# A change to a kernel

A Trainium2 kernel in raw Bass. Each change is traced through the code before it is run; then its result is given, and at the end why.

## The inputs

From the reference program:

~~~python
kernel_name = 'mk_xattn_ffn_d4_seqx_r8_6072d8'
~~~

The reference program's inputs, by name, type and shape:

~~~text
x: float32 [4, 512, 128]
ctx_1024: float32 [4, 32, 128]
mask_B_ik0: int32 [4]
mask_Bx1xSxS2_bk1: bool [4, 1, 512, 32]
L0_xattn_Wq: float32 [128, 512]
L0_xattn_Wk: float32 [128, 512]
L0_xattn_Wv: float32 [128, 512]
L0_xattn_Wo: float32 [512, 128]
L0_xattn_bo: float32 [128]
L0_ffn_gate_w: float32 [8, 128]
L0_ffn_gate_b: float32 [8]
L0_ffn_expert_bias: float32 [8]
L0_ffn_w1: float32 [8, 128, 512]
L0_ffn_b1: float32 [8, 512]
L0_ffn_w2: float32 [8, 512, 128]
L0_ffn_b2: float32 [8, 128]
L1_xattn_Wq: float32 [128, 128]
L1_xattn_Wk: float32 [128, 128]
L1_xattn_Wv: float32 [128, 128]
L1_xattn_Wo: float32 [128, 128]
L1_ffn_gate: float32 [128, 16]
L1_ffn_W1: float32 [16, 128, 256]
L1_ffn_b1: float32 [16, 256]
L1_ffn_W2: float32 [16, 256, 128]
L1_ffn_b2: float32 [16, 128]
L2_xattn_Wq: float32 [128, 128]
L2_xattn_bq: float32 [128]
L2_xattn_Wk: float32 [128, 128]
L2_xattn_bk: float32 [128]
L2_xattn_Wv: float32 [128, 128]
L2_xattn_bv: float32 [128]
L2_xattn_Wo: float32 [128, 128]
L2_xattn_bo: float32 [128]
L2_ffn_fast_b: float32 [16, 16]
L2_ffn_w_fc: float32 [512, 128]
L2_ffn_w_proj: float32 [128, 512]
L2_ffn_u: float32 [512, 16]
L2_ffn_v: float32 [16, 128]
L2_ffn_gate: float32 []
L3_xattn_Wq: float32 [128, 128]
L3_xattn_Wk: float32 [128, 128]
L3_xattn_Wv: float32 [128, 128]
L3_xattn_Wo: float32 [128, 128]
L3_ffn_signatures_raw: float32 [64, 128]
L3_ffn_knot_values: float32 [8]
L3_ffn_temperature: float32 [1]
L3_ffn_compress_w1: float32 [128, 32]
L3_ffn_compress_b1: float32 [32]
L3_ffn_compress_w2: float32 [32, 2]
L3_ffn_compress_b2: float32 [2]
L3_ffn_spline_w1: float32 [64, 2, 16]
L3_ffn_spline_b1: float32 [64, 16]
L3_ffn_spline_w2: float32 [64, 16, 1]
L3_ffn_spline_b2: float32 [64, 1]
L3_ffn_directions: float32 [64, 128]
L3_ffn_norm_gamma: float32 [128]
L3_ffn_norm_beta: float32 [128]
L3_ffn_output_scale: float32 [1]
~~~

## The kernel

This version passes the check below. Parts that the changes do not touch are left out, as marked.

~~~python
from contextlib import ExitStack
import concourse.bass as bass
from concourse import mybir
F32 = mybir.dt.float32
F32R = mybir.dt.float32r
U8 = mybir.dt.uint8
I32 = mybir.dt.int32
ALU = mybir.AluOpType
ACT = mybir.ActivationFunctionType
AX_X = mybir.AxisListType.X
P = 128
B, S, D = 4, 512, 128
W = S // P
# ... lines 14 to 18 left out
EPS = 1e-5
# ... lines 20 to 23 left out
KNOTS = 8
CL, TPC = 8, 8
NT = CL * TPC
T = B * W
# ... lines 28 to 31 left out
GRID = 16
TAB = 4 * GRID + 1 + D
COMP = 32
def build(nc, A, out):
    ctx = ExitStack()
    with ctx:
        def sb(name, cols, parts=P, dt=F32):
            return ctx.enter_context(nc.sbuf_tensor(name, [parts, cols], dt))
        def sem(name):
            return ctx.enter_context(nc.semaphore(name))
        x = sb("x", B * S)
        bank = [ctx.enter_context(nc.psum_tensor(f"bank{i}", [P, 512], F32)) for i in range(8)]
        xT_ps, s_ps, e_ps, o_ps, y_ps = bank[0], bank[2:4], bank[4:6], [bank[6], bank[1]], bank[7]
        ident = sb("ident", P)
        ones = sb("ones", P)
        onerow = sb("onerow", P, parts=1)
# ... lines 48 to 54 stand in the diff
        rstd = sb("rstd", W)
        nmr = sb("nmr", W)
        xn = sb("xn", S)
        ctxT = sb("ctxT", B * SK)
        peT = sb("peT", SK)
        hcT = sb("hcT", B * SK)
        ctxR = sb("ctxR", B * P)
# ... lines 62 to 81 left out
        aB = {2: VW0, 4: VW0, 6: sb("aB6", B * 512)}
# ... lines 83 to 94 left out
        xnT_all = sb("xnT_all", B * S)
# ... lines 96 to 110 left out
        before = sb("before", 16 * 16)
# ... lines 112 to 121 left out
        slots = sb("slots", 3 * T, dt=I32)
        esc = A0[0:1, 0:64 * 16]
        es_f = sb("es_f", 64, parts=1)
        es = sb("es", 64, parts=1, dt=I32)
# ... lines 126 to 145 left out
        raw = sb("raw", NT)
        sgq = sb("sgq", 2 * NT)
        rhs7 = sb("rhs7", CL + NT)
        csum = sb("csum", 2 * CL)
        cw1 = sb("cw1", COMP)
        cb1 = sb("cb1", 1, parts=COMP)
        cw2 = sb("cw2", 2, parts=COMP)
        cb2 = sb("cb2", 2)
        table = sb("table", TAB, parts=NT)
        knots = sb("knots", KNOTS)
        dknots = sb("dknots", KNOTS)
# ... lines 157 to 164 stand in the diff
        h7 = e_sb[0:COMP, 0:2 * S]
        comp7 = sb("comp7", T * 2)
        par7 = kB[:, 0:T * (TAB - D)]
        g7, g7b = (kB[:, T * (TAB - D) + i * T * GRID:T * (TAB - D) + (i + 1) * T * GRID] for i in range(2))
        mag7 = sb("mag7", T)
        y7 = h_sb[:, 0:B * S]
        xb7 = h_sb[:, B * S:2 * B * S]
        xn7 = vZ[:, 0:B * S]
# ... lines 173 to 183 left out
        s_var = sem("s_var")
        s_rstd = sem("s_rstd")
        s_xn = sem("s_xn")
        s_xT = sem("s_xT")
        s_xnT = sem("s_xnT")
# ... lines 189 to 195 left out
        s_pw = sem("s_pw")
# ... lines 197 to 205 left out
        s_on = sem("s_on")
# ... lines 207 to 209 left out
        s_res = sem("s_res")
# ... lines 211 to 231 left out
        s_yb = sem("s_yb")
        s_ys = [sem(f"s_ys{r}") for r in range(2)]
        s_gat = [sem(f"s_gat{b}") for b in range(B)]
        s_gad = sem("s_gad")
        s_h5, s_r5, s_q5 = sem("s_h5"), sem("s_r5"), sem("s_q5")
        s_sc, s_hc7, s_hg7, s_cp7, s_cb7, s_th7 = (sem(n) for n in (
            "s_sc", "s_hc7", "s_hg7", "s_cp7", "s_cb7", "s_th7"))
# ... lines 239 to 244 stand in the diff
        def one_bank(b):
# ... lines 246 to 251 stand in the diff
        att_before = {2: 0, 4: 4, 6: 8}
        moe_before = {1: 0, 3: 4}
        tile_before = {1: 0, 3: SLOT_TILES[1]}
        gather_before = {1: 0, 3: 16 * T * TOPK[1]}
        landed = {1: 16 * W * TOPK[1], 3: 16 * W * (TOPK[1] + TOPK[3])}
        def norm_no(l, b):
            return {(5, 0): 19, (4, 3): 20}.get((l, b), 4 * l + b)
        NSL = max(SLOT_TILES.values())
        xbuf = nc.dram_tensor("xbuf", (NSL * P, D), F32, kind="Internal").ap()
        ybuf = nc.dram_tensor("ybuf", (NSL * P, D), F32, kind="Internal").ap()
        def groups(buf):
            return buf.rearrange("(g w p) f -> p g w f", w=GT, p=P)
# ... lines 264 to 266 left out
        def _(sp):
# ... lines 268 to 316 left out
            load(s_c7, cw1[:, :], A["L3_ffn_compress_w1"])
            load(s_c7, cb1[:, :], A["cb1"])
            load(s_c7, cw2[:, :], A["L3_ffn_compress_w2"])
            load(s_c7, cb2[:, :], rows(A["L3_ffn_compress_b2"]))
            load(s_c7, table[:, :], A["table"])
            load(s_c7, knots[:, :], rows(A["L3_ffn_knot_values"]))
            load(s_c7, temp[:, 0:1], rows(A["L3_ffn_temperature"]))
# ... lines 324 to 359 left out
            for b in range(B):
                sp.wait_ge(s_o7, b + 1)
                sp.dma_start(out[b].rearrange("(w p) f -> p w f", p=P),
                             tile_of(y7, b, S).rearrange("p (w f) -> p w f", w=W)).then_inc(s_out, 16)
            sp.wait_ge(s_out, 16 * B)
        @block.gpsimd
        def _(pool):
            nc.gpsimd.memset(mhalf[:, :], -0.5).then_inc(s_set, 1)
            nc.gpsimd.memset(onerow[:, :], 1.0).then_inc(s_set, 1)
            nc.gpsimd.memset(ones[:, :], 1.0).then_inc(s_res, 1)
# ... lines 370 to 372 left out
            nc.gpsimd.memset(zero[:, :], 0.0).then_inc(s_set, 1)
            nc.gpsimd.memset(gsel[:, :], 0.0).then_inc(s_set, 1)
            pool.wait_ge(s_set, 7)
            pool.wait_ge(s_res, 1)
            def power(n):
                pool.wait_ge(s_var, n + 1)
# ... lines 379 to 385 stand in the diff
                pool.wait_ge(s_slot, 1 if l == 1 else 2)
                pool.wait_ge(s_zero, loads["s_zero"])
                for k in range(TOPK[l]):
                    for t in range(T):
                        c = k * T + t
                        nc.gpsimd.indirect_dma_start(xbuf[0:SLOT_TILES[l] * P], bass.IndirectOffsetOnAxis(slots[:, c:c + 1], 0), tile_of(xn_all, t), None).then_inc(s_sc_x, 16)
# ... lines 392 to 397 left out
            def add_bo(b):
                pool.wait_ge(s_xn, norm_no(4, b) + 1)
                nc.gpsimd.tensor_tensor(tile_of(x, b, S).rearrange("p (w f) -> p w f", w=W),
                                        tile_of(x, b, S).rearrange("p (w f) -> p w f", w=W),
                                        bo4[:, :].unsqueeze(1).to_broadcast([P, W, D]), ALU.add).then_inc(s_bo, 1)
            for n in range(2 * B):
                power(n)
            for l in MOE:
# ... lines 406 to 419 left out
                else:
                    power(norm_no(5, 0))
                    power(norm_no(4, 3))
                    add_bo(B - 1)
                    for n in range(21, 24):
                        power(n)
            for n in range(24, 32):
                power(n)
            pool.wait_ge(s_c7, loads["s_c7"])
            for b in range(B):
                pool.wait_ge(s_res, 21)
# ... lines 431 to 439 stand in the diff
            def bn(n, src):
                for w in range(W):
                    v.bn_stats(stats[:, w * 6:w * 6 + 6], src(w))
                dve.drain()
                if n:
                    dve.wait_ge(s_rstd, n)
                for w in range(W):
                    v.bn_aggr(mv[:, 2 * w:2 * w + 2], stats[:, w * 6:w * 6 + 6])
                dve.drain()
                v.tensor_scalar_add(veps[:, :], mv[:, 1:2 * W:2], EPS).then_inc(s_var, 1)
            def stats_of(n, b):
                dve.drain()
                bn(n, lambda w: tile_of(x, b * W + w))
            def normed(n, b, dst=None):
                dve.wait_ge(s_rstd, n + 1)
                if n:
                    dve.wait_ge(s_xT, n)
                for w in range(W):
                    i = v.tensor_scalar(tile_of(xn if dst is None else dst, w), tile_of(x, b * W + w), mv[:, 2 * w:2 * w + 1],
                                        rstd[:, w:w + 1], ALU.subtract, ALU.mult)
# ... lines 460 to 463 left out
            def add_y(layer, b):
# ... lines 465 to 469 left out
                v.tensor_tensor(tile_of(x, b, S), tile_of(x, b, S), y[:, :], ALU.add).then_inc(s_res, 1)
# ... lines 471 to 473 left out
            v.tensor_tensor(hcT[:, :].rearrange("p (b j) -> p b j", b=B), ctxT[:, :].rearrange("p (b j) -> p b j", b=B),
                            peT[:, :].unsqueeze(1).to_broadcast([P, B, SK]), ALU.add)
            v.tensor_copy(ctxR[:, :].rearrange("p (b r j) -> p b r j", b=B, r=HC),
                          ctxT[:, :].rearrange("p (b j) -> p b j", b=B).unsqueeze(2).to_broadcast([P, B, HC, SK])).then_inc(s_hc, 1)
# ... lines 478 to 496 left out
            def prepare(l):
# ... lines 498 to 503 left out
                if l == 4:
                    v.tensor_reduce(wqs[:, 0:1], wq[l][:, :], AX_X, ALU.add)
                    dve.drain()
                    v.tensor_tensor(wqs[:, 1:2], bq[:, :], wqs[:, 0:1], ALU.subtract)
                    dve.drain()
                    v.tensor_scalar(wqs[:, 0:1], wqs[:, 1:2], 1.0 / D, None, ALU.mult)
                    dve.drain()
                    v.tensor_scalar(wq[l][:, :], wq[l][:, :], wqs[:, 0:1], None, ALU.add)
                for b in range(B):
                    v.tensor_tensor(kB[:, b * 512:(b + 1) * 512].rearrange("p (h j) -> p h j", h=H),
                                    kT[:, b * SK:(b + 1) * SK].unsqueeze(1).to_broadcast([P, H, SK]),
                                    mask16[:, :].unsqueeze(2).to_broadcast([P, H, SK]), ALU.mult).then_inc(s_kB, 1)
                dve.wait_ge(s_v, i_l + 1)
                vb = vB[l][:, :].rearrange("p (t c) -> p t c", c=VC)
                v.tensor_tensor(vb[:, :, 0:HC * DH].rearrange("p t (h d) -> p t h d", h=HC),
                                bank[1][:, :].rearrange("p (t h d) -> p t h d", h=HC, d=DH),
                                mask4[:, :].unsqueeze(1).unsqueeze(3).to_broadcast([P, B * 4, HC, DH]), ALU.mult)
                v.tensor_copy(vb[:, :, HC * DH:VC], mask4[:, :].unsqueeze(1).to_broadcast([P, B * 4, HC])).then_inc(s_vB, 1)
            def ternary(wt, s0, parts):
# ... lines 523 to 525 left out
                v.tensor_reduce(sc5[:, s0:s0 + parts], ab[:, :].rearrange("p (c f) -> p c f", c=parts), AX_X, ALU.add)
# ... lines 527 to 532 left out
                for c in range(parts):
                    k = s0 + c
                    v.tensor_scalar(ab[:, c * n:(c + 1) * n], wt[:, c * n:(c + 1) * n], sc5[:, 4 + k:5 + k], sc5[:, k:k + 1], ALU.is_gt, ALU.mult)
                    v.tensor_scalar(t5[:, c * n:(c + 1) * n], wt[:, c * n:(c + 1) * n], sc5[:, 8 + k:9 + k], sc5[:, k:k + 1], ALU.is_lt, ALU.mult)
                dve.drain()
                v.tensor_tensor(ab[:, :], ab[:, :], t5[:, :], ALU.subtract).then_inc(s_pv, 1)
# ... lines 539 to 554 left out
            def prepare7():
                dve.wait_ge(s_c7, loads["s_c7"])
                v.tensor_scalar(sgq[:, 0:NT], raw[:, :], 0.3, None, ALU.is_gt)
                v.tensor_scalar(sgq[:, NT:2 * NT], raw[:, :], -0.3, None, ALU.is_lt)
                dve.drain()
                v.tensor_tensor(sgq[:, 0:NT], sgq[:, 0:NT], sgq[:, NT:2 * NT], ALU.subtract)
                dve.drain()
                v.tensor_tensor(sgq[:, 0:NT], sgq[:, 0:NT], raw[:, :], ALU.subtract)
                dve.drain()
                sigs = rhs7[:, CL:CL + NT]
                v.tensor_tensor(sigs, raw[:, :], sgq[:, 0:NT], ALU.add)
# ... lines 566 to 581 left out
                v.tensor_scalar(temp[:, 1:2], temp[:, 0:1], -1.0, None, ALU.mult).then_inc(s_pv, 1)
            wide = [P, 32, KW]
            def w_scores(b):
# ... lines 585 to 588 left out
                v.tensor_tensor(tile_of(p0, b % 2, 256).rearrange("p (g j) -> p g j", j=KW), s,
                                m0[:, :].unsqueeze(2).to_broadcast(wide), ALU.subtract).then_inc(s_sub0, 1)
            def w_probs(b):
# ... lines 592 to 597 left out
                v.tensor_tensor(e, e, r0[:, :].unsqueeze(2).to_broadcast(wide), ALU.mult).then_inc(s_p0, 1)
# ... lines 599 to 619 left out
            def max_sub(l, t):
# ... lines 621 to 634 left out
                v.tensor_tensor(tile_of(e_sb, t % 2, 512).rearrange("p (h j) -> p h j", h=H), s,
                                m.unsqueeze(2).to_broadcast([P, H, SK]), ALU.subtract).then_inc(s_sub, 1)
            def normalise(l, p):
# ... lines 638 to 645 left out
                v.tensor_tensor(tile_of(on, p % 2, 2 * P).rearrange("p (c h d) -> p c h d", c=8, h=HC),
                                o[:, :, 0:HC * DH].rearrange("p c (h d) -> p c h d", h=HC),
                                r.unsqueeze(3).to_broadcast([P, 8, HC, DH]), ALU.mult).then_inc(s_on, 1)
            def period(l, t):
                if 0 <= t + 1 < T:
                    max_sub(l, t + 1)
                if t >= 3 and t % 2 and t < T + 3:
                    normalise(l, (t - 3) // 2)
                if l == 2 and t in (3, 7):
                    b = (t + 5) // W
                    add_experts(1, b)
                    stats_of(norm_no(2, b), b)
                if l == 4 and t in (2, 6, 10):
                    b = (t + 2) // W
                    add_experts(3, b)
                    stats_of(norm_no(4, b), b)
                if l == 6 and t == 1:
                    stats_of(norm_no(6, 3), 3)
                if t >= 8 and t % W == 0 and t < 8 + T:
                    b = t // W - 2
                    add_y(l, b)
                    stats_of(norm_no(l + 1, b), b)
            def first_largest(one, vals, n):
                w_ = [P, T, n]
                most, first = gred[:, 0:T], gred[:, T:2 * T]
                v.tensor_reduce(most, vals, AX_X, ALU.max)
                dve.drain()
                v.tensor_tensor(one, vals, most.unsqueeze(2).to_broadcast(w_), ALU.is_equal)
                dve.drain()
                v.tensor_tensor(one, one, desc[:, 16 - n:16].unsqueeze(1).to_broadcast(w_), ALU.mult)
                dve.drain()
                v.tensor_reduce(first, one, AX_X, ALU.max)
                dve.drain()
                v.tensor_tensor(one, one, first.unsqueeze(2).to_broadcast(w_), ALU.is_equal)
                dve.drain()
            def gating(l):
# ... lines 682 to 703 left out
                v.tensor_tensor(three(gv), logit, most.unsqueeze(2).to_broadcast(w_), ALU.subtract).then_inc(s_gsub, 1)
# ... lines 705 to 736 left out
                for k_ in range(3):
                    v.tensor_reduce(gk[:, k_ * T:(k_ + 1) * T], three(slot_of[k_]), AX_X, ALU.add)
                dve.drain()
            def route(l):
# ... lines 741 to 746 left out
                v.tensor_tensor(over, total.unsqueeze(2).to_broadcast([P, E, 16]), full[:, :].unsqueeze(1).to_broadcast([P, E, 16]), ALU.is_gt)
                dve.drain()
                v.tensor_reduce(ntile[:, 0:E], over, AX_X, ALU.add)
                dve.drain()
                earlier = cmp_[:, 0:E * E].rearrange("p (e f) -> p e f", e=E)
                v.tensor_tensor(earlier, ntile[:, 0:E].unsqueeze(1).to_broadcast([P, E, E]),
                                before[:, :].rearrange("p (e f) -> p e f", e=16)[:, 0:E, 0:E], ALU.mult)
                dve.drain()
                v.tensor_reduce(first[:, 0:E], earlier, AX_X, ALU.add)
                dve.drain()
                v.tensor_tensor(ends[:, 0:E], first[:, 0:E], ntile[:, 0:E], ALU.add)
                v.tensor_scalar(base[:, 0:E], first[:, 0:E], float(P), -1.0, ALU.mult, ALU.add)
                dve.drain()
                at = slot_at[:, 0:T * E].rearrange("p (t e) -> p t e", e=E)
                v.tensor_tensor(at, rank, base[:, 0:E].unsqueeze(1).to_broadcast([P, T, E]), ALU.add)
                past = esc[:, 0:NS * E].rearrange("p (s e) -> p s e", e=E)
                v.tensor_tensor(past, number[:, 0:NS].unsqueeze(2).to_broadcast([1, NS, E]), ends[0:1, 0:E].unsqueeze(1).to_broadcast([1, NS, E]), ALU.is_ge)
# ... lines 764 to 766 left out
                v.tensor_reduce(es_f[:, 0:NS], past, AX_X, ALU.add)
                dve.drain()
                for k in range(K):
                    v.tensor_reduce(slot_f[:, k * T:(k + 1) * T], slot_of[k][:, 0:T * E].rearrange("p (t e) -> p t e", e=E), AX_X, ALU.add)
                v.tensor_scalar(es_f[:, 0:NS], es_f[:, 0:NS], float(E - 1), None, ALU.min)
# ... lines 772 to 838 left out
            stats_of(norm_no(2, 1), 1)
            for t in range(-1, 21):
                period(2, t)
# ... lines 842 to 852 left out
            for t in range(-1, 18):
                period(4, t)
            squares(0)
            squares(1)
            period(4, 20)
            for b in range(2):
                add_y(5, b)
                stats_of(24 + b, b)
                squares(b + 2)
# ... lines 862 to 933 stand in the diff
            def half(buf, hf, n):
                return buf[:, hf * (T // 2) * n:(hf + 1) * (T // 2) * n].rearrange("p (w n) -> p w n", n=n)
            for hf in range(2):
                ws = slice(hf * T // 2, (hf + 1) * T // 2)
                wide = [P, T // 2, GRID]
                g, g2 = half(g7, hf, GRID), half(g7b, hf, GRID)
                dve.wait_ge(s_par, 4 * hf + 4)
                v.tensor_tensor(g, par[:, ws, 0:GRID], co[:, ws, 0:1].to_broadcast(wide), ALU.mult)
                v.tensor_tensor(g2, par[:, ws, GRID:2 * GRID], co[:, ws, 1:2].to_broadcast(wide), ALU.mult)
# ... lines 943 to 945 left out
                v.tensor_tensor(g, g, par[:, ws, 2 * GRID:3 * GRID], ALU.add)
                dve.drain()
                v.scalar_tensor_tensor(g, g, 0.0, par[:, ws, 3 * GRID:4 * GRID], ALU.max, ALU.mult)
                dve.drain()
                m = mag7[:, ws]
                v.tensor_reduce(m, g, AX_X, ALU.add)
                dve.drain()
                v.tensor_tensor(m, m, par[:, ws, 4 * GRID], ALU.add)
                dve.drain()
# ... lines 955 to 970 stand in the diff
                dve.wait_ge(s_xb, b + 1)
                v.tensor_tensor(y, y, tile_of(xb7, b, S), ALU.add).then_inc(s_o7, 1)
        @block.scalar
        def _(act):
            a = nc.scalar
            def copy_xT(n, dst):
                act.wait_ge(s_xT, n + 1)
                a.copy(dst, xT_ps[:, :]).then_inc(s_xnT, 1)
            def all_of(b):
                return tile_of(xnT_all, b, S)
            def w_exp(b):
                act.wait_ge(s_sub0, b + 1)
                p = tile_of(p0, b % 2, 256)
                a.activation(p, p, ACT.Exp, scale=DH0 ** -0.5).then_inc(s_exp0, 1)
            def w_copy(b):
                act.wait_ge(s_pP0, b + 1)
                a.copy(tile_of(pT0, b % 2, 512), e_ps[b % 2][0:64, :]).then_inc(s_pT0, 1)
# ... lines 988 to 1003 left out
            def normed(l, b):
                n = norm_no(l, b)
                act.wait_ge(s_rstd, n + 1)
                act.wait_ge(s_xT, n)
                dst = {3: tile_of(xn_all, b, S), 7: tile_of(xn7, b, S)}.get(l, xn)
                for w in range(W):
                    i = a.activation(tile_of(dst, w), tile_of(x, b * W + w), ACT.Identity, bias=nmr[:, w:w + 1], scale=rstd[:, w:w + 1])
                i.then_inc(s_xn, 1)
            def turned(l, b):
                n = norm_no(l, b)
                act.wait_ge(s_xT, n + 1)
                if l == 4:
                    a.activation(all_of(b), xT_ps[:, :], ACT.Identity, bias=ones[:, 0:1]).then_inc(s_xnT, 1)
                else:
                    a.copy(all_of(b), xT_ps[:, :]).then_inc(s_xnT, 1)
            def exp(l, t):
                act.wait_ge(s_sub, att_before[l] * W + t + 1)
                e = tile_of(e_sb, t % 2, 512)
                a.activation(e, e, ACT.Exp, scale=1.0 if l == 2 else DH ** -0.5).then_inc(s_exp, 1)
            def copy(l, t):
                act.wait_ge(s_e, att_before[l] * W + t + 1)
                a.copy(tile_of(eT, t % 2, 512), e_ps[t % 2][:, :]).then_inc(s_eT, 1)
            def copy_o(l, b):
                act.wait_ge(s_oP, att_before[l] + b + 1)
                a.copy(oT[:, :], y_ps[:, :]).then_inc(s_oT, 1)
            def copy_logits(b):
                act.wait_ge(s_g, B + b + 1)
                a.copy(lg3[:, b * 64:(b + 1) * 64], xT_ps[:, 0:64]).then_inc(s_lg, 1)
            def period(l, t):
                if l == 2 and t in (1, 5, 9):
                    turned(2, (t + 3) // W)
                if l == 6 and t == 4:
                    turned(6, 3)
                if t >= 11 and t % W == 3 and t < 11 + T and not (l == 4 and t == 11):
                    turned(l + 1, (t - 11) // W)
                if l == 4 and t == 10:
                    turned(5, 0)
                if l == 2 and t >= 13 and t % W == 1:
                    copy_logits((t - 13) // W)
                if 0 <= t < T:
                    copy(l, t)
                if 0 <= t + 1 < T:
                    exp(l, t + 1)
                if t >= 6 and t % W == 2 and t < 6 + T:
                    copy_o(l, (t - 6) // W)
                if l == 2 and t in (0, 4, 8):
                    normed(2, (t + 4) // W)
                if l == 4 and t in (2, 6, 10):
                    normed(4, (t + 2) // W)
                    turned(4, (t + 2) // W)
                if l == 6 and t == 2:
                    normed(6, 3)
                if t >= 9 and t % W == 1 and t < 9 + T:
                    normed(l + 1, (t - 9) // W)
            def prepare(l, stage):
                i_l = AL.index(l)
                if stage == 0:
# ... lines 1061 to 1063 left out
                    if l == 4:
                        a.activation(kT[:, :], bank[0][:, 0:P], ACT.Identity, bias=bk[:, 0:1]).then_inc(s_kT, 1)
                    else:
                        a.copy(kT[:, :], bank[0][:, 0:P]).then_inc(s_kT, 1)
                else:
                    b = stage - 1
                    act.wait_ge(s_a, 4 * i_l + b + 1)
                    a.copy(aB[l][:, b * 512:(b + 1) * 512], bank[b % 2][:, :]).then_inc(s_aB, 1)
            def moe(l):
                E, C = MOE[l]
                tb, R = tile_before[l], RING[l]
                def rows(s, u, early):
# ... lines 1076 to 1078 left out
                    a.copy(tile_of(xsT, u % 2), bank[4 + u % 2][:, 0:P]).then_inc(s_xc, 1)
                def relu(s, u, early):
# ... lines 1081 to 1083 left out
                    for c in range(C):
                        i = a.activation(hT[:, (u % 2) * 512 + c * P:(u % 2) * 512 + (c + 1) * P], bank[2 + u % 2][:, c * P:(c + 1) * P],
                                         ACT.Relu, bias=b1s[:, (u % R) * C + c:(u % R) * C + c + 1])
# ... lines 1087 to 1103 left out
            for t in range(-1, 26):
                period(2, t)
            act.wait_ge(s_gsub, 1)
            a.activation(gv[:, :], gv[:, :], ACT.Exp).then_inc(s_gexp, 1)
# ... lines 1108 to 1118 left out
            for t in range(-1, 18):
                period(4, t)
            relu5(0)
            for t in (18, 19):
                period(4, t)
            relu5(1)
            period(4, 21)
            relu5(2)
            period(4, 23)
            normed(6, 0)
            turned(6, 0)
            relu5(3)
            normed(6, 1)
            turned(6, 1)
# ... lines 1133 to 1152 stand in the diff
                for w in range(2 * b, 2 * b + 2):
# ... lines 1154 to 1159 stand in the diff
            pe.wait_ge(s_c0, loads["s_c0"])
            pe.wait_ge(s_hc, 1)
            for c in range(4):
                i = mm(tile_of(bank[0], c), tile_of(wk0, c), hcT[:, :], start=True, stop=True)
            i.then_inc(s_pp, 1)
            for c in range(4):
                i = mm(tile_of(bank[1], c), tile_of(wv0, c), hcT[:, :], start=True, stop=True)
            i.then_inc(s_pp, 1)
            pe.wait_ge(s_pv, 1)
            for g in range(2):
                r = 64 * g
                for c in range(4):
                    i = mm(tile_of(bank[2 + g], c), wq0T[r:r + 64, c * P:(c + 1) * P], kT0[r:r + 64, c * P:(c + 1) * P],
# ... lines 1173 to 1176 left out
            for t in range(B * W):
                for c in range(4):
                    i = mm(tile_of(bank[4 + t // 4], t % 4)[0:64], vz[:, c, t, :], tile_of(wo0, c), start=(c == 0), stop=(c == 3))
                if t % 4 == 3:
                    i.then_inc(s_pp, 1)
            def transposes(n, src=None):
                pe.wait_ge(s_xn, n + 1)
                if not (isinstance(n, int) and n == 0):
                    pe.wait_ge(s_xnT, n)
# ... lines 1186 to 1188 left out
            def bias_then(layer):
                if layer in bo_row:
                    mm(y_ps[:, :], onerow[0:1, :], bo_row[layer][0:1, :], start=True, stop=False, skip_group_check=True)
            def y_matmul(layer, w, lhsT, rhs, first=True, last=True):
                biased = layer in bo_row
                return mm(tile_of(y_ps, w), lhsT, rhs, start=(first and not biased), stop=last, skip_group_check=biased)
            def w_scores(b):
                pe.wait_ge(s_xnT, b + 1)
                for w in range(W):
                    i = mm(s_ps[b % 2][:, w * 64:(w + 1) * 64], tile_of(xnT_all, b * W + w), A0[:, (b * W + w) * 64:(b * W + w + 1) * 64], start=True, stop=True)
# ... lines 1199 to 1204 left out
            def w_out(b):
                pe.wait_ge(s_res, b + 1)
# ... lines 1207 to 1211 left out
            def logits(l, b):
                E = MOE[l][0]
                pe.wait_ge(s_xnT, 4 * l + b + 1)
                for w in range(W):
                    t = b * W + w
                    i = mm(bank[1][:, t * E:(t + 1) * E] if l == 1 else xT_ps[:, w * E:(w + 1) * E], tile_of(xnT_all, t), gw[l][:, :], start=True, stop=True)
# ... lines 1218 to 1244 left out
            def turn_x(l, b):
                n = norm_no(l, b)
                src = {3: tile_of(xn_all, b, S), 7: tile_of(xn7, b, S)}.get(l, xn)
                pe.wait_ge(s_xn, n + 1)
                pe.wait_ge(s_xnT, n)
# ... lines 1250 to 1254 left out
            def scores(l, t):
                g = att_before[l] * W + t
                if t % W == 0:
                    pe.wait_ge(s_xnT, norm_no(l, t // W) + 1)
                if t >= 2:
                    pe.wait_ge(s_sub, g - 1)
                mm(s_ps[t % 2][:, :], tile_of(xnT_all, t), aB[l][:, (t // W) * 512:(t // W + 1) * 512], start=True, stop=True).then_inc(s_s, 1)
# ... lines 1262 to 1266 left out
            def outputs(l, t):
                p, at = t // 2, (t % 2) * 4 * VC
                pe.wait_ge(s_eT, att_before[l] * W + t + 1)
                if p >= 2:
                    pe.wait_ge(s_on, att_before[l] * 2 + p - 1)
                elif l == 6:
                    pe.wait_ge(s_res, res_before[6] + p)
                for c in range(4):
                    i = mm(o_ps[p % 2][:, at + c * VC:at + (c + 1) * VC],
# ... lines 1276 to 1278 left out
            def o_turn(l, b):
                pe.wait_ge(s_on, att_before[l] * 2 + 2 * b + 2)
                pe.wait_ge(s_res, b + (res_before[l] + 1))
# ... lines 1282 to 1289 left out
            def period(l, t):
                late = l == 4 and t in (2, 6, 10)
                if 0 <= t + 2 < T and not late:
                    scores(l, t + 2)
                if t >= 6 and t % W == 2 and t < 6 + T:
                    o_turn(l, (t - 6) // W)
                if 0 <= t < T:
                    e_turn(l, t)
                if t >= 7 and t % W == 3 and t < 7 + T:
                    project(l, (t - 7) // W)
                if 0 <= t - 1 < T:
                    outputs(l, t - 1)
                if l == 2 and t in (0, 4, 8):
                    turn_x(2, (t + 4) // W)
                if l == 6 and t == 3:
                    turn_x(6, 3)
                if t >= 10 and t % W == 2 and t < 10 + T:
                    turn_x(l + 1, (t - 10) // W)
                if l == 2 and t >= 12 and t % W == 0:
                    logits(3, (t - 12) // W)
                if late:
                    turn_x(4, (t + 2) // W)
                    scores(l, t + 2)
            def prepare(l, stage):
                i_l = AL.index(l)
                if stage == 0:
# ... lines 1316 to 1319 left out
                    mm(bank[0][:, 0:P], wk[l][:, :], ctxT[:, :], start=True, stop=True).then_inc(s_k, 1)
                    for b in range(B):
                        i = mm(tile_of(bank[1], b), tile_of(ctxR, b), wv[l][:, :], start=True, stop=(l != 4), skip_group_check=(l == 4))
                        if l == 4:
                            i = mm(tile_of(bank[1], b), onerow[0:1, :], bv_row[0:1, :], start=False, stop=True, skip_group_check=True)
                    i.then_inc(s_v, 1)
                else:
# ... lines 1327 to 1332 left out
                    mm(bank[b % 2][:, :], wq[l][:, :], kB[:, b * 512:(b + 1) * 512], start=True, stop=True).then_inc(s_a, 1)
            def prepare5(stage):
                if stage < 2:
# ... lines 1336 to 1342 left out
                    if stage == 1:
                        mm(bank[0][0:16, 0:P], fbT[:, :], v5[:, :], start=True, stop=True).then_inc(s_pp, 1)
                else:
                    pe.wait_ge(s_pv, 12)
                    mm(bank[1][:, :], t1[:, :], u5T[:, :], start=True, stop=True).then_inc(s_pp, 1)
            def ranks(l):
                E = MOE[l][0]
                pe.wait_ge(s_sel, 1 if l == 1 else 2)
                mm(bank[2][:, 0:(T + 1) * E], tri[:, :], gsel[:, 0:(T + 1) * E], start=True, stop=False, skip_group_check=True)
                for t in range(T):
                    i = mm(bank[2][:, (t + 1) * E:(T + 1) * E].rearrange("p (n e) -> p n e", e=E), ones[:, :],
                           gsel[:, t * E:(t + 1) * E].unsqueeze(1).to_broadcast([P, T - t, E]), start=False, stop=(t == T - 1), skip_group_check=True)
                i.then_inc(s_rank, 1)
            def moe(l):
# ... lines 1357 to 1365 left out
                def hidden(s, u, early):
# ... lines 1367 to 1370 left out
                    for c in range(C):
                        h = mm(tile_of(bank[2 + u % 2], c), w1s[:, (u % R) * n + c * P:(u % R) * n + (c + 1) * P], tile_of(xsT, u % 2), start=True, stop=True)
                    h.then_inc(s_hh, 1)
                def second(s, u, early):
# ... lines 1375 to 1378 left out
                    for c in range(C):
                        y = mm(bank[6 + u % 2][:, 0:P], hT[:, (u % 2) * 512 + c * P:(u % 2) * 512 + (c + 1) * P],
# ... lines 1381 to 1405 left out
            for t in range(-2, 25):
                period(2, t)
# ... lines 1408 to 1413 left out
            def hidden5(b):
                pe.wait_ge(s_xnT, norm_no(5, b) + 1)
                for c in range(4):
                    if b:
                        pe.wait_ge(s_r5, b * 4 + (c - 3))
                    mm(bank[2 + c][:, :], tile_of(wfcT, c), tile_of(xnT_all, b, S), start=True, stop=True).then_inc(s_h5, 1)
            def second5(b):
                pe.wait_ge(s_q5, b * 4 + 4)
                if b < 2:
                    pe.wait_ge(s_on, 4 * B - 1 + b)
                else:
                    pe.wait_ge(s_res, b + res_before[5])
                for w in range(W):
                    for c in range(4):
                        k = (b % 2) * 4 + c
                        i = mm(tile_of(o_ps[b % 2], w), h_sb[:, k * S + w * P:k * S + (w + 1) * P], tile_of(wpjT, c), start=(c == 0), stop=(c == 3))
                i.then_inc(s_y, 1)
            pe.wait_ge(s_aB, 8)
            for t in range(-2, 17):
                period(4, t)
            hidden5(0)
            period(4, 18)
            hidden5(1)
            period(4, 19)
            second5(0)
            hidden5(2)
            period(4, 22)
            second5(1)
            turn_x(6, 0)
            hidden5(3)
            second5(2)
            turn_x(6, 1)
            second5(3)
            pe.wait_ge(s_aB, 12)
# ... lines 1448 to 1477 stand in the diff
                i.then_inc(s_ohP, 1)
            for b in range(B):
                pe.wait_ge(s_ohT, b + 1)
                for w in range(W):
                    t = b * W + w
                    i = mm(table_bank(t)[:, (t % 2) * TAB:(t % 2 + 1) * TAB], oneT7[:, (b % 2) * S + w * P:(b % 2) * S + (w + 1) * P], table[:, :], start=True, stop=True)
                    if w % 2:
                        i.then_inc(s_tb, 1)
def constants(np):
# ... lines 1487 to 1489 left out
    denom = np.power(f(10000.0), f(2.0) * np.arange(D // 2, dtype=f) / f(D))
    ang = pos / denom
    pe = np.zeros((SK, D), f)
# ... lines 1493 to 1498 left out
        "before": np.tile((e[None, :] < e[:, None]).astype(f).reshape(1, 256), (P, 1)),
# ... lines 1500 to 1508 left out
def kernel(**inputs):
# ... lines 1510 to 1523 left out
    A["ctxT"] = lay(I["ctx_1024"].reshape(B * SK, D).T)
# ... lines 1525 to 1537 left out
    for l, name in ((1, "L0_ffn_"), (3, "L1_ffn_")):
# ... lines 1539 to 1542 left out
        A[f"w2_{l}"] = lay(I[name + u + "2"].reshape(E, C, P, D).transpose(0, 2, 1, 3).reshape(E, P, C * D))
# ... lines 1544 to 1547 left out
    A["cb1"] = lay(I["L3_ffn_compress_b1"][:, None])
    A["table"] = lay(np.concatenate([I["L3_ffn_spline_w1"].reshape(NT, 2 * GRID), I["L3_ffn_spline_b1"],
                                     I["L3_ffn_spline_w2"].reshape(NT, GRID), I["L3_ffn_spline_b2"],
# ... lines 1551 to 1553 left out
    out = nc.dram_tensor("out_0", (B, S, D), F32, kind="ExternalOutput").ap()
# ... lines 1555 to 1557 left out
~~~

## The check

Each version is built for the chip and then run in the instruction-level simulator with its race detector on. The run must end, and the outputs must be finite and agree with the reference within bounds. A version can fail by a data race, a semaphore race, a deadlock, NaN or inf, wrong values, a read of memory that it has not written, or a refusal by the build. The simulator fills memory that was never written with NaN and refuses most reads of bytes that still belong to an earlier tile.

## Change 1, to the kernel above

~~~diff
--- before.py
+++ after.py
@@ -48,7 +48,7 @@
         mask16 = sb("mask16", H)
         mask4 = sb("mask4", HC)
         desc = sb("desc", 16)
-        mhalf = sb("mhalf", W)
+        mhalf = sb("mhalf", 2 * W)
         stats = sb("stats", W * 6)
         mv = sb("mv", W * 2)
         veps = sb("veps", W)
@@ -157,8 +157,11 @@
         temp = sb("temp", 2)
         oscale = sb("oscale", 1)
         gamma, beta = sb("gamma", P), sb("beta", P)
-        sc7 = aB[4][:, 0:T * (CL + NT)]
-        c7 = sb("c7", 12 * T * 8)
+        sc7 = aB[4][:, 0:T * NT]
+        c7 = sb("c7", 8 * T * 8)
+        part7 = xnT_all[:, 0:2 * (KNOTS - 1) * T * 8]
+        idx7 = sb("idx7", T * 8, dt=I32)
+        st7, mv7, ve7, rs7, nm7 = sb("st7", T * 6), sb("mv7", T * 2), sb("ve7", T), sb("rs7", T), sb("nm7", T)
         sel7 = wall[:, 0:T * NT]
         one7 = wall[:, T * NT:2 * T * NT]
         oneT7 = eT[0:NT, 0:2 * S]
@@ -239,6 +242,8 @@
         s_sg, s_ex, s_oh, s_ohP, s_ohT, s_tb, s_par, s_yd, s_o7 = (sem(n) for n in (
             "s_sg", "s_ex", "s_oh", "s_ohP", "s_ohT", "s_tb", "s_par", "s_yd", "s_o7"))
         s_xb = sem("s_xb")
+        s_ev = sem("s_ev")
+        s_n7 = sem("s_n7")
         s_out = sem("s_out")
         def tile_of(buf, i, n=P):
             return buf[:, i * n:(i + 1) * n]
@@ -246,6 +251,8 @@
             return bank[(0, 1, 6, 7)[b]]
         def table_bank(w):
             return bank[(2, 3, 4, 5, 0, 1, 6, 7)[w // 2]]
+        def hidden_bank(b):
+            return bank[(1, 6, 7, 0)[b]]
         def batch_of(b):
             return x[:, bass.ds(b * S, S)]
         res_before = {0: 0, 2: 4, 4: 8, 5: 12, 6: 16}
@@ -379,7 +386,7 @@
                 if n:
                     pool.wait_ge(s_xn, n)
                 nc.gpsimd.tensor_scalar(nmr[:, :], mv[:, 0:2 * W:2], -1.0, None, ALU.mult)
-                nc.gpsimd.tensor_tensor(rstd[:, :], veps[:, :], mhalf[:, :], ALU.pow).then_inc(s_pw, 1)
+                nc.gpsimd.tensor_tensor(rstd[:, :], veps[:, :], mhalf[:, 0:W], ALU.pow).then_inc(s_pw, 1)
                 pool.wait_ge(s_pw, n + 1)
                 nc.gpsimd.tensor_tensor(nmr[:, :], nmr[:, :], rstd[:, :], ALU.mult).then_inc(s_rstd, 1)
             def scatter(l):
@@ -431,9 +438,13 @@
                 nc.gpsimd.tensor_tensor(tile_of(xb7, b, S).rearrange("p (w f) -> p w f", w=W),
                                         tile_of(x, b, S).rearrange("p (w f) -> p w f", w=W),
                                         beta[:, :].unsqueeze(1).to_broadcast([P, W, D]), ALU.add).then_inc(s_xb, 1)
-            for b in range(B):
-                pool.wait_ge(s_var, 32 + b + 1)
-                nc.gpsimd.tensor_tensor(rstd[:, :], veps[:, :], mhalf[:, :], ALU.pow).then_inc(s_rstd, 1)
+            for hf in range(2):
+                h = slice(hf * T // 2, (hf + 1) * T // 2)
+                pool.wait_ge(s_var, 33 + hf)
+                nc.gpsimd.tensor_scalar(nm7[:, h], mv7[:, hf * T:(hf + 1) * T:2], -1.0, None, ALU.mult)
+                nc.gpsimd.tensor_tensor(rs7[:, h], ve7[:, h], mhalf[:, :], ALU.pow).then_inc(s_pw, 1)
+                pool.wait_ge(s_pw, 33 + hf)
+                nc.gpsimd.tensor_tensor(nm7[:, h], nm7[:, h], rs7[:, h], ALU.mult).then_inc(s_rstd, 1)
         @block.vector
         def _(dve):
             v = nc.vector
@@ -862,72 +873,75 @@
             add_y(5, 2)
             stats_of(26, 2)
             add_y(5, 3)
-            for t in range(-1, 21):
-                period(6, t)
             def c7_(i):
                 return c7[:, i * T * 8:(i + 1) * T * 8]
             def per_tile(i):
                 return c7_(i).rearrange("p (w n) -> p w n", w=T)
+            n_sc = CL + NT
+            def cluster_scores(b):
+                dve.wait_ge(s_sc, b + 1)
+                v.tensor_scalar(per_tile(0)[:, b * W:(b + 1) * W], bank[2 + b][:, 0:W * n_sc].rearrange("p (w n) -> p w n", w=W)[:, :, 0:CL],
+                                temp[:, 1:2], 88.0, ALU.mult, ALU.min).then_inc(s_sg, 1)
+            for t in range(-1, 20):
+                period(6, t)
+            cluster_scores(0)
+            cluster_scores(1)
+            period(6, 20)
+            cluster_scores(2)
             def calibrate(dst, fl):
                 idx, low, dif, t = c7_(4), c7_(5), c7_(6), c7_(7)
-                v.tensor_scalar(idx, fl, 1.0, None, ALU.is_ge)
-                for k in range(2, KNOTS - 1):
-                    dve.drain()
-                    v.scalar_tensor_tensor(idx, fl, float(k), idx, ALU.is_ge, ALU.add)
+                n = T * 8
+                v.tensor_copy(idx7[:, :], fl)
+                dve.drain()
+                v.scalar_tensor_tensor(low, idx7[:, :], float(KNOTS - 2), fl, ALU.min, ALU.is_gt)
+                dve.drain()
+                v.scalar_tensor_tensor(idx, idx7[:, :], float(KNOTS - 2), low, ALU.min, ALU.subtract)
                 dve.drain()
                 v.tensor_tensor(t, fl, idx, ALU.subtract)
-                v.tensor_scalar(low, idx, 0.0, knots[:, 0:1], ALU.is_equal, ALU.mult)
-                v.tensor_scalar(dif, idx, 0.0, dknots[:, 0:1], ALU.is_equal, ALU.mult)
-                for k in range(1, KNOTS - 1):
-                    u = 8 + 2 * (k % 2)
-                    v.tensor_scalar(c7_(u), idx, float(k), knots[:, k:k + 1], ALU.is_equal, ALU.mult)
-                    v.tensor_scalar(c7_(u + 1), idx, float(k), dknots[:, k:k + 1], ALU.is_equal, ALU.mult)
-                    dve.drain()
-                    v.tensor_tensor(low, low, c7_(u), ALU.add)
-                    v.tensor_tensor(dif, dif, c7_(u + 1), ALU.add)
+                for k in range(KNOTS - 1):
+                    v.tensor_scalar(part7[:, k * n:(k + 1) * n], idx, float(k), knots[:, k:k + 1], ALU.is_equal, ALU.mult)
+                for k in range(KNOTS - 1):
+                    v.tensor_scalar(part7[:, (KNOTS - 1 + k) * n:(KNOTS + k) * n], idx, float(k), dknots[:, k:k + 1], ALU.is_equal, ALU.mult)
+                dve.drain()
+                v.tensor_reduce(low, part7[:, 0:(KNOTS - 1) * n].rearrange("p (k n) -> p n k", k=KNOTS - 1), AX_X, ALU.add)
+                v.tensor_reduce(dif, part7[:, (KNOTS - 1) * n:2 * (KNOTS - 1) * n].rearrange("p (k n) -> p n k", k=KNOTS - 1), AX_X, ALU.add)
                 dve.drain()
                 v.tensor_tensor(t, t, dif, ALU.mult)
                 dve.drain()
                 v.tensor_tensor(dst, t, low, ALU.add)
                 dve.drain()
-            n_sc = CL + NT
-            def scaled(b):
-                dve.wait_ge(s_sc, b + 1)
-                v.tensor_scalar(tile_of(sc7, b, W * n_sc), s_ps[b % 2][:, 0:W * n_sc], temp[:, 1:2], 88.0, ALU.mult, ALU.min).then_inc(s_sg, 1)
-            def sigmoid(b):
-                s = tile_of(sc7, b, W * n_sc)
-                dve.wait_ge(s_ex, b + 1)
-                v.tensor_scalar(s, s, 1.0, None, ALU.add)
-                dve.drain()
-                v.reciprocal(s, s)
-                dve.drain()
-                v.tensor_scalar(s, s, float(KNOTS - 1), None, ALU.mult)
-            for b in range(B):
-                scaled(b)
-                sigmoid(b)
+            def sigmoid(buf, count):
+                dve.wait_ge(s_ex, count)
+                v.tensor_scalar(buf, buf, 1.0, None, ALU.add)
+                dve.drain()
+                v.reciprocal(buf, buf)
+                dve.drain()
+                v.tensor_scalar(buf, buf, float(KNOTS - 1), None, ALU.mult)
+                dve.drain()
+            cluster_scores(3)
+            sigmoid(c7_(0), 1)
+            dve.wait_ge(s_hc7, B)
+            calibrate(c7_(1), c7_(0))
+            dve.wait_ge(s_cp7, B)
+            v.tensor_tensor(comp7[:, :].rearrange("p (w i) -> p w i", w=T), bank[2][:, 0:2 * T].rearrange("p (w i) -> p w i", w=T),
+                            cb2[:, :].unsqueeze(1).to_broadcast([P, T, 2]), ALU.add).then_inc(s_cb7, 1)
+            first_largest(per_tile(2), per_tile(1), CL)
+            dve.wait_ge(s_ev, B)
+            v.tensor_tensor(sel7[:, :].rearrange("p (w c t) -> p w c t", w=T, t=TPC),
+                            sc7[:, :].rearrange("p (w c t) -> p w c t", w=T, t=TPC),
+                            per_tile(2).unsqueeze(3).to_broadcast([P, T, CL, TPC]), ALU.mult)
             dve.drain()
-            sc = sc7[:, :].rearrange("p (w n) -> p w n", w=T)
-            v.tensor_copy(per_tile(0), sc[:, :, 0:CL])
+            v.tensor_reduce(per_tile(0), sel7[:, :].rearrange("p (w c t) -> p w t c", w=T, t=TPC), AX_X, ALU.add)
             dve.drain()
-            calibrate(c7_(1), c7_(0))
-            first_largest(per_tile(2), per_tile(1), CL)
-            sel = sel7[:, :].rearrange("p (w t c) -> p w t c", w=T, t=TPC)
-            for t in range(TPC):
-                v.tensor_tensor(sel[:, :, t], sc[:, :, CL:].rearrange("p w (c t) -> p w t c", t=TPC)[:, :, t], per_tile(2), ALU.mult)
-            dve.drain()
-            v.tensor_reduce(c7_(0), sel7[:, :].rearrange("p (n c) -> p n c", c=CL), AX_X, ALU.add)
-            dve.drain()
+            v.tensor_scalar(c7_(0), c7_(0), temp[:, 1:2], 88.0, ALU.mult, ALU.min).then_inc(s_sg, 1)
+            sigmoid(c7_(0), 2)
             calibrate(c7_(1), c7_(0))
             first_largest(per_tile(3), per_tile(1), TPC)
             for b in range(B):
-                for w in range(b * W, (b + 1) * W):
-                    i = v.tensor_tensor(one7[:, w * NT:(w + 1) * NT].rearrange("p (c t) -> p c t", t=TPC),
-                                        per_tile(2)[:, w].unsqueeze(2).to_broadcast([P, CL, TPC]),
-                                        per_tile(3)[:, w].unsqueeze(1).to_broadcast([P, CL, TPC]), ALU.mult)
-                i.then_inc(s_oh, 1)
-            dve.wait_ge(s_cp7, B)
-            v.tensor_tensor(comp7[:, :].rearrange("p (w i) -> p w i", w=T), bank[1][:, 0:2 * T].rearrange("p (w i) -> p w i", w=T),
-                            cb2[:, :].unsqueeze(1).to_broadcast([P, T, 2]), ALU.add).then_inc(s_cb7, 1)
+                ws = slice(b * W, (b + 1) * W)
+                v.tensor_tensor(one7[:, b * W * NT:(b + 1) * W * NT].rearrange("p (w c t) -> p w c t", w=W, t=TPC),
+                                per_tile(2)[:, ws].unsqueeze(3).to_broadcast([P, W, CL, TPC]),
+                                per_tile(3)[:, ws].unsqueeze(2).to_broadcast([P, W, CL, TPC]), ALU.mult).then_inc(s_oh, 1)
             dve.wait_ge(s_th7, 1)
             par = par7[:, :].rearrange("p (w n) -> p w n", w=T)
             co = comp7[:, :].rearrange("p (w i) -> p w i", w=T)
@@ -955,16 +969,19 @@
                 v.tensor_scalar(m, m, oscale[:, 0:1], None, ALU.mult)
                 dve.drain()
                 for w in range(hf * T // 2, (hf + 1) * T // 2):
-                    i = v.scalar_tensor_tensor(tile_of(y7, w), table_bank(w)[:, (w % 2) * TAB + TAB - D:(w % 2 + 1) * TAB],
-                                               mag7[:, w:w + 1], tile_of(xn7, w), ALU.mult, ALU.add)
+                    v.scalar_tensor_tensor(tile_of(y7, w), table_bank(w)[:, (w % 2) * TAB + TAB - D:(w % 2 + 1) * TAB],
+                                           mag7[:, w:w + 1], tile_of(xn7, w), ALU.mult, ALU.add)
+                dve.drain()
+                for w in range(hf * T // 2, (hf + 1) * T // 2):
+                    v.bn_stats(st7[:, w * 6:w * 6 + 6], tile_of(y7, w))
+                dve.drain()
+                for w in range(hf * T // 2, (hf + 1) * T // 2):
+                    v.bn_aggr(mv7[:, 2 * w:2 * w + 2], st7[:, w * 6:w * 6 + 6])
+                dve.drain()
+                v.tensor_scalar_add(ve7[:, ws], mv7[:, hf * T + 1:(hf + 1) * T:2], EPS).then_inc(s_var, 1)
             for b in range(B):
                 y = tile_of(y7, b, S)
-                dve.drain()
-                bn(32 + b, lambda w: tile_of(y, w))
-                dve.wait_ge(s_rstd, 33 + b)
-                for w in range(W):
-                    v.tensor_scalar(tile_of(y, w), tile_of(y, w), mv[:, 2 * w:2 * w + 1], rstd[:, w:w + 1], ALU.subtract, ALU.mult)
-                dve.drain()
+                dve.wait_ge(s_n7, b + 1)
                 y3 = y.rearrange("p (w f) -> p w f", w=W)
                 v.tensor_tensor(y3, y3, gamma[:, :].unsqueeze(1).to_broadcast([P, W, D]), ALU.mult)
                 dve.drain()
@@ -1133,20 +1150,30 @@
             normed(6, 2)
             period(6, -1)
             turned(6, 2)
-            for t in range(24):
+            def tile_scores(b):
+                act.wait_ge(s_sg, b + 1)
+                a.copy(sc7[:, b * W * NT:(b + 1) * W * NT].rearrange("p (w n) -> p w n", w=W),
+                       bank[2 + b][:, 0:W * (CL + NT)].rearrange("p (w n) -> p w n", w=W)[:, :, CL:]).then_inc(s_ev, 1)
+            for t in range(20):
                 period(6, t)
+            tile_scores(0)
+            tile_scores(1)
+            period(6, 21)
+            tile_scores(2)
+            period(6, 23)
             act.wait_ge(s_c7, loads["s_c7"])
-            for b in range(B):
-                act.wait_ge(s_sg, b + 1)
-                e = tile_of(sc7, b, W * (CL + NT))
-                a.activation(e, e, ACT.Exp).then_inc(s_ex, 1)
+            act.wait_ge(s_sg, B)
+            a.activation(c7[:, 0:T * 8], c7[:, 0:T * 8], ACT.Exp).then_inc(s_ex, 1)
+            tile_scores(3)
             for b in range(B):
                 act.wait_ge(s_hc7, b + 1)
                 if b >= 2:
                     act.wait_ge(s_cp7, b - 1)
-                a.activation(tile_of(h7, b % 2, S), bank[4 + b][0:COMP, :], ACT.Gelu, bias=cb1[:, 0:1]).then_inc(s_hg7, 1)
+                a.activation(tile_of(h7, b % 2, S), hidden_bank(b)[0:COMP, :], ACT.Gelu, bias=cb1[:, 0:1]).then_inc(s_hg7, 1)
             act.wait_ge(s_cb7, 1)
             a.activation(comp7[:, :], comp7[:, :], ACT.Tanh).then_inc(s_th7, 1)
+            act.wait_ge(s_sg, B + 1)
+            a.activation(c7[:, 0:T * 8], c7[:, 0:T * 8], ACT.Exp).then_inc(s_ex, 1)
             for b in range(B):
                 act.wait_ge(s_ohP, b + 1)
                 a.copy(tile_of(oneT7, b % 2, S), one_bank(b)[0:NT, :]).then_inc(s_ohT, 1)
@@ -1154,6 +1181,11 @@
                     act.wait_ge(s_tb, w + 1)
                     a.copy(par7[:, 2 * w * (TAB - D):(2 * w + 2) * (TAB - D)].rearrange("p (w n) -> p w n", w=2),
                            table_bank(2 * w)[:, 0:2 * TAB].rearrange("p (w n) -> p w n", w=2)[:, :, 0:TAB - D]).then_inc(s_par, 1)
+            for b in range(B):
+                act.wait_ge(s_rstd, 33 + b // 2)
+                for w in range(b * W, (b + 1) * W):
+                    i = a.activation(tile_of(y7, w), tile_of(y7, w), ACT.Identity, bias=nm7[:, w:w + 1], scale=rs7[:, w:w + 1])
+                i.then_inc(s_n7, 1)
         @block.tensor
         def _(pe):
             mm = nc.tensor.matmul
@@ -1448,30 +1480,40 @@
             for t in range(-2, 0):
                 period(6, t)
             turn_x(6, 2)
-            for t in range(23):
+            def scores7(b):
+                n = CL + NT
+                pe.wait_ge(s_xnT, norm_no(7, b) + 1)
+                for w in range(W):
+                    i = mm(bank[2 + b][:, w * n:(w + 1) * n], tile_of(xnT_all, b * W + w), rhs7[:, :], start=True, stop=True)
+                i.then_inc(s_sc, 1)
+            def compress7(b):
+                mm(hidden_bank(b)[0:COMP, :], cw1[:, :], tile_of(xnT_all, b, S), start=True, stop=True).then_inc(s_hc7, 1)
+            for t in range(18):
                 period(6, t)
             pe.wait_ge(s_c7, loads["s_c7"])
-            n = CL + NT
-            for b in range(B):
-                pe.wait_ge(s_xnT, b + 29)
-                if b >= 2:
-                    pe.wait_ge(s_sg, b - 1)
-                for w in range(W):
-                    i = mm(s_ps[b % 2][:, w * n:(w + 1) * n], tile_of(xnT_all, b * W + w), rhs7[:, :], start=True, stop=True)
-                i.then_inc(s_sc, 1)
-                if b == B - 1:
-                    pe.wait_ge(s_res, 21)
-                mm(bank[4 + b][0:COMP, :], cw1[:, :], tile_of(xnT_all, b, S), start=True, stop=True).then_inc(s_hc7, 1)
+            scores7(0)
+            scores7(1)
+            for t in (18, 19):
+                period(6, t)
+            scores7(2)
+            pe.wait_ge(s_on, 6 * B)
+            compress7(0)
+            compress7(1)
+            period(6, 22)
+            scores7(3)
+            pe.wait_ge(s_res, 21)
+            compress7(2)
+            compress7(3)
+            pe.wait_ge(s_ev, 1)
             for b in range(B):
                 pe.wait_ge(s_hg7, b + 1)
                 for w in range(W):
                     t = b * W + w
-                    i = mm(bank[1][:, 2 * t:2 * t + 2], h7[:, (b % 2) * S + w * P:(b % 2) * S + (w + 1) * P], cw2[:, :], start=True, stop=True)
+                    i = mm(bank[2][:, 2 * t:2 * t + 2], h7[:, (b % 2) * S + w * P:(b % 2) * S + (w + 1) * P], cw2[:, :], start=True, stop=True)
                 i.then_inc(s_cp7, 1)
+            pe.wait_ge(s_cb7, 1)
             for b in range(B):
                 pe.wait_ge(s_oh, b + 1)
-                if b == 1:
-                    pe.wait_ge(s_cb7, 1)
                 for w in range(W):
                     t = b * W + w
                     i = nc.tensor.transpose(one_bank(b)[0:NT, w * P:(w + 1) * P], one7[:, t * NT:(t + 1) * NT], ident[:, :])
~~~

### Trace

1. The hunks in order.
   - `mhalf` grows to 8 columns.
   - `sc7` shrinks to T*NT = 1024 columns. `c7` shrinks to 8 slices of 128. `part7` aliases `xnT_all`. New: `idx7` (int32) and `st7, mv7, ve7, rs7, nm7`.
   - New semaphores `s_ev` and `s_n7`, and `hidden_bank` = banks 1, 6, 7, 0.
   - `power` takes `mhalf[:, 0:W]`. The final pool loop runs per half.
   - DVE: cluster scores interleave with attention, `calibrate` is rewritten, tile scores are selected before the sigmoid, `comp7` reads bank 2, and final statistics run per half.
   - ACT: `tile_scores`, two Exps on `c7_(0)`, hidden banks, and the final affine.
   - PE: `scores7` into banks 2..5, `compress7`, and the second compress product into bank 2.

2. Sizes. `part7` needs 2*7*128 = 1792 columns of the 2048 in `xnT_all`. `calibrate` uses slices 4..7 and the callers use 0..3, so eight slices suffice. `c7` frees 2048 bytes. The additions are 16 + 512 + 384 + 128 + 3*64 = 1232 bytes, so space falls.

3. Are any periods lost? PE now runs 0..17, 18, 19, 22. For l = 6, `o_turn` runs at 6, 10, 14, 18, `project` at 7, 11, 15, 19, and `turn_x` at 3, 10, 14, 18, 22. Nothing falls at 20 or 21. ACT runs 0..19, 21, 23: `normed` at 2, 9, 13, 17, 21, `turned` at 4, 11, 15, 19, 23, and the last `copy_o` at 18. Trips 20 and 22 are empty. DVE keeps every trip up to 20.

4. Does `scores7` overwrite live PSUM? Banks 2 and 3 are `s_ps`, last read by `max_sub` of tiles 14 and 15. PE period 16 ran `outputs(6, 15)`, which waits `s_eT`. That increment follows `copy`, its e_turn and `exp`, whose `act.wait_ge(s_sub, ...)` covers the DVE read. The wait inside `e_turn` is in left-out lines, but `copy` waits on `s_e`, which follows it. Banks 4 and 5 are `e_ps`, whose final ACT reads are exactly what that `s_eT` counts. The inputs wait on `s_xnT` at 29+b. For b = 0, 1 that is ACT periods 11 and 15, for b = 2 it is 19, and for b = 3 it is 23, with PE's `turn_x` issued at 10, 14, 18, 22 before each.

5. Hidden banks. Banks 1 and 6 are `o_ps`. `pe.wait_ge(s_on, 6 * B)` is 24, and layer 6's last normalise gives 8*2+8 = 24. Bank 7 is `y_ps`, read by `add_y(6, 3)`, and `pe.wait_ge(s_res, 21)` precedes `compress7(2)`. Bank 0 is `xT_ps`, last read by `turned(6+1, 3)`, and `scores7(3)` has already waited for 32. All four are free when written.

6. Two engines on one bank. DVE reads bank 2+b and increments `s_sg`. ACT's `tile_scores` waits `s_sg` b+1, so the two reads do not meet. The compress product into bank 2 follows `pe.wait_ge(s_ev, 1)`. Table products reuse bank 2 only after `pe.wait_ge(s_cb7, 1)`. Tables in banks 3..5 follow `s_ohT`, which ACT raises after its tile copies. One-hot transposes into banks 0, 1, 6, 7 follow `s_hg7` reaching 4, the last Gelu read.

7. Can the waits form a cycle?
   - DVE after trip 19 needs `s_sc` 2, which PE gives after trip 17. Trip 17 needs only DVE trips up to about 16.
   - ACT's `tile_scores(0)` and `(1)` need those DVE increments. DVE trip 20 needs `project(6, 3)` in PE trip 19, which needs `copy_o` in ACT trip 18. That feeds ACT trip 21, then PE trip 22, then ACT trip 23, then `scores7(3)`.
   - `tile_scores(2)` sits before ACT trip 23 and needs `s_sg` 3, that is `scores7(2)`, which needs `turned` at ACT 19. No cycle forms.
   - Afterwards Exp waits `s_sg` 4, and DVE waits `s_ex` 1 and `s_hc7` 4. DVE then waits `s_cp7` 4, fed by Gelus that need nothing later from DVE. Tanh waits `s_cb7`, the second Exp waits `s_sg` 5, and DVE issues that increment before waiting `s_ex` 2. It drains.

8. `part7` over `xnT_all`: `dve.wait_ge(s_hc7, B)` precedes the first write. PE's last read of `xnT_all` is `compress7(3)`, later in PE order than `scores7(3)`. The Trainium skill's "TensorE: Matmul & The Clock Gate" states that matmuls complete in program order, so the fourth increment covers them all.

9. `sc7` over `aB[4]` is now written by ACT. The chain `s_sc` → `s_sg` puts that write after PE's layer-4 reads. DVE reads it after `s_ev` 4.

10. Is the new floor right? Take fl = 3.7: the conversion gives 4 if it rounds, `low` = 4 > 3.7 = 1, idx = 3. If it truncates, 3 > 3.7 gives 0 and idx = 3. For fl = 7.0, min(7, 6) = 6, not above 7, idx = 6, as the old loop gave. For fl = 0.2, idx = 0. The old masked sum and the new reduce both add one non-zero term. Each dependent pair has a drain, which includes the one now ending `sigmoid`.

11. Selecting before the sigmoid: `per_tile(2)` is one-hot, so the sum over c returns the chosen raw score exactly. Scaling by `temp[:, 1:2]` and min 88 then match the old order. `sel7` is laid out (w c t) and reduced as `p w t c`. The `one7` view has partition plus three free dims, like the passing `vb` view, and its column is c*8+t, matching `table`. The int32 operand of `scalar_tensor_tensor` is converted to fp32, and the values are at most 7.

12. Final norm counts. `s_var`, `s_pw` and `s_rstd` each stand at 32, and the halves use 33 and 34. `mv7[:, 0:16:2]` has 8 means, and `1:16:2` has 8 variances into `ve7[:, ws]`. `mhalf` has 8 columns, all set by the memset. Pool's first write of `nm7` is read after the `s_pw` wait on the following instruction, in the same partitions. The skill's "GPSIMD Engine Reference" keeps each core on its own partitions in order, so no other core's write is involved.

13. In-place ACT affine on `y7`: batches 0 and 1 wait 33, batches 2 and 3 wait 34. Each follows the half's `s_var`, itself after drains that cover the `y7` writes and the `bn_stats` reads. DVE waits `s_n7` b+1 before gamma. Half 1 on DVE touches other columns. y*rs + (-mean*rs) equals the old expression up to rounding.

14. Weighing: no fault was met. The riskiest access is `part7` over `xnT_all`, closed by `dve.wait_ge(s_hc7, B)`. Next is the compress product in bank 2, closed by `pe.wait_ge(s_ev, 1)`. Residual doubt lies in left-out aliases and in the mixed-dtype operands. The forecast is a pass.

Verdict before the run: it passes the check (chance of passing: 85 in 100).

### Result

The version passed the check. It also gave the right result on a Trainium2 chip.

## Why change 1 passed

A near version deadlocked:

~~~text
DeadlockException: Deadlock detected!
simulate(): machine quiescent with 20 timeline(s) still parked — deadlock:
  core 0 I-240: parked on SemWait { wait: SyncWait { sync_type: semaphore, id: 192, ant_name: Some("s_o7"), wait_mode: sem_ge_imm, wait_value: Some(1), wait_reg: None }, receive_overhead_ns: 0 }
  core 0 I-3337: parked on SemWait { wait: SyncWait { sync_type: semaphore, id: 185, ant_name: Some("s_ex"), wait_mode: sem_ge_imm, wait_value: Some(1), wait_reg: None }, receive_overhead_ns: 7 }
  core 0 I-4394: parked on SemWait { wait: SyncWait { sync_type: semaphore, id: 184, ant_name: Some("s_sg"), wait_mode: sem_ge_imm, wait_value: Some(4), wait_reg: None }, receive_overhead_ns: 8 }
[cut]
~~~

From that version to this one (the hunks that bear on the fault; one other is left out):

~~~diff
--- before.py
+++ after.py
@@ -874,10 +874,19 @@
             stats_of(26, 2)
             add_y(5, 3)
-            for t in range(-1, 21):
-                period(6, t)
             def c7_(i):
                 return c7[:, i * T * 8:(i + 1) * T * 8]
             def per_tile(i):
                 return c7_(i).rearrange("p (w n) -> p w n", w=T)
+            n_sc = CL + NT
+            def cluster_scores(b):
+                dve.wait_ge(s_sc, b + 1)
+                v.tensor_scalar(per_tile(0)[:, b * W:(b + 1) * W], bank[2 + b][:, 0:W * n_sc].rearrange("p (w n) -> p w n", w=W)[:, :, 0:CL],
+                                temp[:, 1:2], 88.0, ALU.mult, ALU.min).then_inc(s_sg, 1)
+            for t in range(-1, 20):
+                period(6, t)
+            cluster_scores(0)
+            cluster_scores(1)
+            period(6, 20)
+            cluster_scores(2)
             def calibrate(dst, fl):
                 idx, low, dif, t = c7_(4), c7_(5), c7_(6), c7_(7)
@@ -902,9 +911,4 @@
                 v.tensor_tensor(dst, t, low, ALU.add)
                 dve.drain()
-            n_sc = CL + NT
-            def cluster_scores(b):
-                dve.wait_ge(s_sc, b + 1)
-                v.tensor_scalar(per_tile(0)[:, b * W:(b + 1) * W], bank[2 + b][:, 0:W * n_sc].rearrange("p (w n) -> p w n", w=W)[:, :, 0:CL],
-                                temp[:, 1:2], 88.0, ALU.mult, ALU.min).then_inc(s_sg, 1)
             def sigmoid(buf, count):
                 dve.wait_ge(s_ex, count)
@@ -1147,15 +1151,19 @@
             period(6, -1)
             turned(6, 2)
-            for t in range(24):
-                period(6, t)
             def tile_scores(b):
                 act.wait_ge(s_sg, b + 1)
                 a.copy(sc7[:, b * W * NT:(b + 1) * W * NT].rearrange("p (w n) -> p w n", w=W),
                        bank[2 + b][:, 0:W * (CL + NT)].rearrange("p (w n) -> p w n", w=W)[:, :, CL:]).then_inc(s_ev, 1)
+            for t in range(20):
+                period(6, t)
+            tile_scores(0)
+            tile_scores(1)
+            period(6, 21)
+            tile_scores(2)
+            period(6, 23)
             act.wait_ge(s_c7, loads["s_c7"])
             act.wait_ge(s_sg, B)
             a.activation(c7[:, 0:T * 8], c7[:, 0:T * 8], ACT.Exp).then_inc(s_ex, 1)
-            for b in range(B):
-                tile_scores(b)
+            tile_scores(3)
             for b in range(B):
                 act.wait_ge(s_hc7, b + 1)
~~~

The easiest break was the `s_sg` count. ACT holds the first Exp behind `act.wait_ge(s_sg, B)`, that is 4. DVE's `sigmoid(c7_(0), 1)` holds itself behind `s_ex` 1, which that Exp gives. Every one of the four increments must therefore be issued by DVE before the sigmoid. This version does so with `cluster_scores(0)`, `cluster_scores(1)`, `period(6, 20)`, `cluster_scores(2)` and then `cluster_scores(3)`.

In the near version the function is only defined beside `sigmoid`. The three calls for batches 0 to 2 appear only as added lines, and no printed hunk touches `cluster_scores(3)`. By that count `s_sg` stopped at 1; the message itself shows only that it stayed below 4. The message fits: one timeline parked on `s_sg` value 4 (likely ACT), one on `s_ex` value 1 (likely DVE), and the first `s_o7` wait behind them (likely the output store). The rule comes from the code: a wait for four increments needs four issued ahead of the wait that depends on it.

The new interleaving adds no cycle. `scores7(0)` and `scores7(1)` precede the DVE calls that wait for them. `tile_scores(2)` needs DVE trip 20, which rests on ACT trip 18 and PE trip 19, both issued earlier.

The trace in hindsight. Step 7 decided it: it followed `s_sg` to 4, then `s_ex`, and found that the queues drain. 

Step 7 is thin in one place: `s_sg` 3 needs DVE's trip 20 and `cluster_scores(2)` as well as `scores7(2)`, and that path closes too. It also never counted the four calls aloud, the very count that the near version missed.

Step 4 rested on the left-out wait in `e_turn`, step 9 on reads of `aB[4]` that are partly left out, and step 10 covered both conversion roundings instead of guessing. The simulator pass settles the doubt about aliases and mixed-dtype operands for the checker; the chip run gave the right result on its own evidence.

To carry over. When a per-batch helper's calls are spread between attention periods on one engine, count the calls against the total that another engine waits for, and check that all of them precede any wait for what that engine gives only after its wait for that total.
